# A change to a kernel

A Trainium2 kernel in raw Bass. Each change is traced through the code before it is run; then its result is given, and at the end why.

## The inputs

From the reference program:

~~~python
kernel_name = 'mk_seq_preln_d2_jaxref_r8_ab8d63'
~~~

The reference program's inputs, by name, type and shape:

~~~text
L0_attn_x: float32 [1, 1024, 256]
L0_attn_Wq: float32 [256, 256]
L0_attn_Wk: float32 [256, 256]
L0_attn_Wv: float32 [256, 256]
L0_attn_Wo: float32 [256, 256]
L0_ffn_w_gate_up: float32 [2048, 256]
L0_ffn_w_down: float32 [256, 1024]
L1_attn_wq: float32 [256, 2048]
L1_attn_wk: float32 [256, 512]
L1_attn_wv: float32 [256, 512]
L1_attn_wo: float32 [2048, 256]
L1_ffn_w_fc: float32 [1024, 256]
L1_ffn_w_proj: float32 [256, 1024]
~~~

## The kernel

This version passes the check below. Parts that the changes do not touch are left out, as marked.

~~~python
from contextlib import ExitStack
import concourse.bass as bass
from concourse import mybir
F32 = mybir.dt.float32
F32R = mybir.dt.float32r
F16 = mybir.dt.float16
BF16 = mybir.dt.bfloat16
ALU = mybir.AluOpType
ACT = mybir.ActivationFunctionType
AX = mybir.AxisListType
P = 128
BANK = 512
LN_EPS = 1e-5
BIT_EPS = 1e-6
Q_B = 128.0
MASKED = -1e30
def transformer_program(nc, x_in, wq_a, wk_a, wv_a, wo_a, w_gate_up, w_down,
                        wq_b, wk_b, wv_b, wo_b, w_fc, w_proj, cos_in, sin_in, out):
    T, C = x_in.shape[1], x_in.shape[2]
    NT = T // P
    KC = C // P
    F = w_down.shape[1]
    NF = F // P
    HEAD = 64
    NG = wk_b.shape[1] // HEAD
# ... lines 26 to 33 left out
    identf = sb("identf", 24, [P], F32)
# ... lines 35 to 53 left out
    wgu_nat = sb("wgu_nat", 64, [2 * NF, C], F32)
    wguT_hi = sb("wguT_hi", 80, [KC, 2 * F], F32R)
    wguT_lo = sb("wguT_lo", 96, [KC, 2 * F], F32R)
    wdnT_hi = sb("wdnT_hi", 112, [NF, C], F32R)
    wdnT_lo = sb("wdnT_lo", 120, [NF, C], F32R)
    silu = sb("silu", 128, [2, BANK], F32)
    h32 = sb("h32", 132, [3, BANK], F32)
    hT_hi = sb("hT_hi", 138, [2 * NF, BANK], F32R)
    hT_lo = sb("hT_lo", 170, [2 * NF, BANK], F32R)
    wfc_nat = sb("wfc_nat", 64, [NF, C], F32)
# ... lines 64 to 66 left out
    fcT = sb("fcT", 96.5, [NF, KC, P], F16)
    pjT = sb("pjT", 100.5, [KC, NF, P], F16)
# ... lines 69 to 76 left out
    KQ = 5 * HEAD
# ... lines 78 to 104 left out
    zT_hi = sb("zT_hi", 154, [2, NF, P], F16)
    zT_lo = sb("zT_lo", 158, [2, NF, P], F16)
# ... lines 107 to 129 left out
    with ExitStack() as ctx:
        PS = ctx.enter_context(nc.psum_tensor("PS", [P, 8 * BANK], F32))
        def bank(b, n=1):
            return PS[:, b * BANK:(b + n) * BANK]
# ... lines 134 to 179 left out
        roped_raw, rope_mul, rope_added = sem("roped_raw"), sem("rope_mul"), sem("rope_added")
        qkT_done, qk_hi_done, qk_lo_done = sem("qkT_done"), sem("qk_hi_done"), sem("qk_lo_done")
        scores_done, nmax_done, exp_done = sem("scores_done"), sem("nmax_done"), sem("exp_done")
        p_hi_done, p_lo_done = sem("p_hi_done"), sem("p_lo_done")
        pT_hi_landed = [sem(f"pT_hi_landed{b}") for b in range(3)]
        pT_lo_landed = [sem(f"pT_lo_landed{b}") for b in range(3)]
        pv_done, recip_done, norm_done = sem("pv_done"), sem("recip_done"), sem("norm_done")
        oT_done, oT_hi_done, oT_lo_done = sem("oT_done"), sem("oT_hi_done"), sem("oT_lo_done")
        wo_done = sem("wo_done")
        bit_step = sem("bit_step")
        y_centred, y_done = sem("y_centred"), sem("y_done")
        y_mean_done, gelu_scale_done, z_factor_done = sem("y_mean_done"), sem("gelu_scale_done"), sem("z_factor_done")
        fc_done, gelu_done = sem("fc_done"), sem("gelu_done")
        z_mean_done, z_centred, z_squares_done = sem("z_mean_done"), sem("z_centred"), sem("z_squares_done")
        z_var_done, z_rstd_done, z_done = sem("z_var_done"), sem("z_rstd_done"), sem("z_done")
        zT_done, zT_hi_done, zT_lo_done = sem("zT_done"), sem("zT_hi_done"), sem("zT_lo_done")
        pj_done, result_done = sem("pj_done"), sem("result_done")
        x_dram = x_in.rearrange("a (i p) c -> p (a i) c", p=P)
        out_dram = out.rearrange("a (i p) c -> p (a i) c", p=P)
        def rows(w):
            return w.rearrange("(c p) n -> p c n", p=P)
        STEPS = 8 * NG
        PV_LAG = 3
        def of_step(G):
            g, n = G // 8, G % 8
            if g == NG - 1:
                return g, n, n // 2 % 2, 2 * (n // 4) + n % 2
            return g, n, n // 4, n % 4
# ... lines 208 to 213 stand in the diff
            n = 2 * blocks(G, 0)
            return slice(n, 18) if part else slice(0, n)
        RAMP_JOBS = {0: ("", "v6", "v7"), 1: ("q1t0", "q1t1", "r0"), 2: ("r1", "r2", ""), 3: ("r3", "r4", ""),
                     4: ("kt0", "r5", "r6"), 5: ("", "r7", ""), 6: ("kt1", "q0t0", "q0t1"), 7: ("ot0", "", "ot1")}
        JOBS = {0: ("q1t0", "q1t1", "r0"), 1: ("r1", "r2", "ot2"), 2: ("r3", "r4", ""), 3: ("ot3", "r5", "r6"),
                4: ("kt0", "wo0", "r7"), 5: ("", "wo1", "kt1"), 6: ("q0t0", "wo2", "q0t1"), 7: ("ot0", "wo3", "ot1")}
        LAST_JOBS = {0: ("q1t0", "q1t1", ""), 1: ("", "", "ot2"), 2: ("", "", ""), 3: ("ot3", "wo1", ""),
                     4: ("wo2", "", ""), 5: ("ot0", "wo0", ""), 6: ("wo3", "", ""), 7: ("ot1", "po1", "po2")}
        LAST_WO = (1, 2, 0, 3)
        TAIL_TILES = (2, 3, 4, 5, 0, 1, 6, 7)
        def wo_count(gg, j):
            return 4 * gg + (LAST_WO.index(j) if gg >= NG - 2 else j) + 1
        def owner(G, name):
            g = G // 8
            if name[:2] == "wo" or name in ("ot2", "ot3"):
                return g - 1
            return g if name[:2] in ("ot", "q1", "po") or name[:1] == "v" else g + 1
        def job(G, slot):
            if not 0 <= G < STEPS:
                return ""
            name = (RAMP_JOBS if G < 8 else LAST_JOBS if G >= STEPS - 8 else JOBS)[G % 8][slot]
            return name if name and 0 <= owner(G, name) < NG else ""
        RING = []
        for G in range(STEPS):
            RING += [(G, job(G, 0))] if job(G, 0) else []
            RING += [(G, "pv")] if G >= PV_LAG else []
            RING += [(G, job(G, slot)) for slot in (1, 2) if job(G, slot)]
        RING += [(STEPS, "pv"), (STEPS + 1, "pv"), (STEPS, "ot2"), (STEPS + 2, "pv"), (STEPS + 2, "ot3"),
                 (STEPS + 2, "po0"), (STEPS + 2, "po3")] + [(STEPS + 3, f"pj{t}") for t in range(NT)]
        def side_bank(G, name):
            return 6 + RING.index((G, name)) % 2
# ... lines 245 to 247 left out
        HALVES = [slice(0, BANK), slice(BANK, 2 * BANK)]
# ... lines 249 to 268 left out
        def _(sp):
# ... lines 270 to 273 left out
            for j in range(2):
                sp.dma_start(wgu_nat[:, NF * j:NF * (j + 1), :],
                             rows(w_gate_up)[:, NF * j:NF * (j + 1), :]).then_inc(wgu_landed[j], 16)
# ... lines 277 to 290 left out
            sp.wait_ge(gate_up_done, 2 * NF)
            sp.dma_start(fcT[:].rearrange("p b q n -> p (b q) n"), tern[:, 0, :], transpose=True)\
              .then_inc(ternT_landed, 16)
            sp.dma_start(pjT[:].rearrange("p c i n -> p (c i) n"), tern[:, 1, :], transpose=True)\
# ... lines 295 to 304 left out
            for G in range(STEPS):
# ... lines 306 to 315 left out
        def _(pool):
            nc.gpsimd.memset(identf[:], 0.0).then_inc(const_step, 1)
            nc.gpsimd.memset(scratch[:], 0.0).then_inc(const_step, 1)
            pool.wait_ge(const_step, 2)
            nc.gpsimd.affine_select(out=identf[:], in_=identf[:], compare_op=ALU.not_equal, fill=1.0, base=0,
# ... lines 321 to 335 left out
            nc.gpsimd.tensor_copy(picked[:], identf[:])
# ... lines 337 to 346 left out
            def h_low(n):
                pool.wait_ge(h_hi_done, n + 1)
                nc.gpsimd.tensor_tensor(hT_lo[:, n, :], h32[:, n % 3, :], hT_hi[:, n, :].bitcast(F32),
                                        ALU.subtract).then_inc(h_lo_done, 1)
            for n in range(2 * NF):
# ... lines 352 to 354 left out
            def split_wkq_low(g):
                pool.wait_ge(wkq_hi_done, g + 1)
                nc.gpsimd.tensor_tensor(wkq_lo[:], wkq_nat[:], wkq_hi[:].bitcast(F32),
                                        ALU.subtract).then_inc(wkq_split, 1)
            def split_wo_low(g):
                pool.wait_ge(wo_hi_done, g + 1)
                k = g // (NG - 1)
                nc.gpsimd.tensor_tensor(wo_lo[k][:], wo_nat[k][:], wo_hi[k][:].bitcast(F32),
                                        ALU.subtract).then_inc(wo_split, 1)
# ... lines 364 to 373 left out
            def p_low(G, part):
                sl = part_cols(G, part)
                cols = slice(sl.start * P, sl.stop * P)
# ... lines 377 to 379 left out
                nc.gpsimd.tensor_tensor(p16_lo[G % 2][:, cols], probs[G % 2][:, cols], p16_hi[G % 2][:, cols],
                                        ALU.subtract).then_inc(p_lo_done, 1)
            pool.wait_ge(gate_up_done, 2 * NF)
# ... lines 383 to 389 left out
            for G in range(STEPS):
# ... lines 391 to 409 left out
            def y_centre(t):
                pool.wait_ge(moments_done, 3 * NT + t + 1)
                nc.gpsimd.tensor_scalar(y[:, t, :], x[:, TAIL_TILES[t], :], mean_of(3, t), None,
                                        ALU.subtract).then_inc(y_centred, 1)
            def z_mean(t):
                pool.wait_ge(gelu_done, t + 1)
                nc.gpsimd.tensor_scalar(bit[:, 9, t:t + 1], bit[:, 8, t:t + 1], -1.0 / F, None,
                                        ALU.mult).then_inc(z_mean_done, 1)
# ... lines 418 to 445 left out
        def _(act):
            def x_high(st, hf, c, b):
                act.wait_ge(xT_done, 4 * st + 2 * hf + c + 1)
                dst = (yT_hi if st == 3 else xnT_hi)[:, c, hf * BANK:(hf + 1) * BANK]
                nc.scalar.copy(dst, bank(b)).then_inc(xT_hi_done, 1)
            def w_high(k):
# ... lines 452 to 454 left out
                nc.scalar.copy(dst, src).then_inc(wT_hi_done, 1)
            act.wait_ge(chain_pe, 1)
            nc.scalar.copy(gram[:, 0, :], bank(0)[:, 0:C]).then_inc(chain_act, 1)
# ... lines 458 to 460 left out
            nc.scalar.copy(gram_wk[:, 0, :], bank(2)[:, 0:C]).then_inc(chain_act, 1)
            act.wait_ge(wvT_done, 1)
            nc.scalar.copy(wvT_a[:], bank(6).rearrange("p (c n) -> p c n", c=KC)).then_inc(wvT_kept, 1)
# ... lines 464 to 473 left out
            nc.scalar.copy(attn_wo[:, 0, :], bank(2)[:, 0:C]).then_inc(chain_act, 1)
# ... lines 475 to 477 left out
            nc.scalar.copy(mix_hi[:], two_chunks(0)).then_inc(chain_act, 1)
# ... lines 479 to 483 left out
            for n in range(2 * NF):
# ... lines 485 to 501 left out
                if n == 9:
                    act.wait_ge(wv_landed, 16)
                    nc.scalar.copy(wv_hi[:], wv_nat[:]).then_inc(wv_hi_done, 1)
                if n == 10:
                    act.wait_ge(csT_done, 1)
                    nc.scalar.copy(cs[:].rearrange("p t n -> p (t n)"), bank(6, 2)).then_inc(cs_kept, 1)
# ... lines 508 to 521 left out
            def split_wkq_high(g):
# ... lines 523 to 525 left out
                nc.scalar.copy(wkq_hi[:], wkq_nat[:]).then_inc(wkq_hi_done, 1)
            def split_wo_high(g):
                if g == NG - 1:
                    act.wait_ge(wo_last_landed, 16)
                    act.wait_ge(roped_raw, NT * NG)
                    nc.scalar.copy(wo_hi[1][:], wo_nat[1][:]).then_inc(wo_hi_done, 1)
# ... lines 532 to 535 left out
                nc.scalar.copy(wo_hi[0][:], wo_nat[0][:]).then_inc(wo_hi_done, 1)
# ... lines 537 to 541 left out
            def qk_high(which, par, half, b, index):
                act.wait_ge(qkT_done, index + 1)
                if which == "k":
                    nc.scalar.copy(k_hi[par][:, HALVES[half]], bank(b)).then_inc(qk_hi_done, 1)
                else:
                    nc.scalar.mul(q_hi[par][:, HALVES[half]], bank(b), Q_SCALE).then_inc(qk_hi_done, 1)
            def oT_high(gg, m, b):
                act.wait_ge(oT_done, 4 * gg + m + 1)
                nc.scalar.copy(o_cols(oT_hi, gg, m), bank(b).rearrange("p (a n) -> p a n", a=2)).then_inc(oT_hi_done, 1)
            def side(G, slot):
                name = job(G, slot)
                if name[:2] in ("q1", "q0"):
                    qk_high("q", int(name[1]), int(name[-1]), side_bank(G, name), qk_index(G, name))
                elif name[:2] == "kt":
                    qk_high("k", owner(G, name) % 2, int(name[-1]), side_bank(G, name), qk_index(G, name))
                elif name[:2] == "ot":
                    oT_high(owner(G, name), int(name[-1]), side_bank(G, name))
                elif name[:1] == "v":
                    v_high(int(name[-1]))
# ... lines 561 to 570 left out
            def p_high(G, part):
                sl = part_cols(G, part)
                cols = slice(sl.start * P, sl.stop * P)
# ... lines 574 to 576 left out
                nc.scalar.copy(p16_hi[G % 2][:, cols], probs[G % 2][:, cols]).then_inc(p_hi_done, 1)
# ... lines 578 to 595 left out
            for G in range(STEPS):
                g, n, p, r = of_step(G)
                side(G, 0)
                if G:
                    p_high(G - 1, 1)
                exp_unit(G, 0)
                exp_unit(G, 1)
                side(G, 1)
                exp_unit(G, 2)
                exp_unit(G, 3)
                side(G, 2)
                p_high(G, 0)
                if n == 5 and g + 2 < NG:
                    split_wkq_high(g + 2)
                if n == 0 and g + 2 < NG:
                    load_wkq(g + 2)
                if n == (0 if g == NG - 1 else 4):
                    load_wo(g)
                if n == (1 if g == NG - 1 else 2) and g:
                    split_wo_high(g - 1)
                if n == 3 and g == NG - 1:
                    split_wo_high(g)
            p_high(STEPS - 1, 1)
            act.wait_ge(moments_done, 3 * NT + 4)
            nc.scalar.activation(y_nmean, moments[:, 3, 0:8:2], ACT.Identity, scale=-1.0).then_inc(y_mean_done, 1)
            act.wait_ge(y_mean_done, 1)
            for t in range(4):
                nc.scalar.activation(y[:, t, :], x[:, TAIL_TILES[t], :], ACT.Identity,
                                     bias=y_nmean[:, t:t + 1]).then_inc(y_centred, 1)
# ... lines 625 to 631 stand in the diff
                if t >= 2:
                    act.wait_ge(z_squares_done, t - 1)
                nc.scalar.activation(gelu[:, t % 2, :], bank(2 * (t % 2), 2), ACT.Gelu, scale=bit[:, 3, t:t + 1],
                                     accum_out=bit[:, 8, t:t + 1]).then_inc(gelu_done, 1)
            def centre(t):
                act.wait_ge(z_mean_done, t + 1)
                if t >= 2:
                    act.wait_ge(zT_done, t - 1)
# ... lines 640 to 645 stand in the diff
                                     accum_out=bit[:, 10, t:t + 1]).then_inc(z_squares_done, 1)
            for c in range(KC):
                x_high(3, 0, c, 4 + c)
            oT_high(NG - 1, 2, side_bank(STEPS, "ot2"))
            gelu_of(0)
            centre(0)
            oT_high(NG - 1, 3, side_bank(STEPS + 2, "ot3"))
            squares(0)
            gelu_of(1)
            centre(1)
            squares(1)
            z_high(0)
            gelu_of(2)
            centre(2)
            gelu_of(3)
# ... lines 661 to 674 stand in the diff
                nc.vector.bn_stats(stats[:, 6 * i:6 * i + 6], x[:, i, :]).then_inc(stats_done, 1)
                dve.wait_ge(stats_done, st * NT + i + 1)
                nc.vector.bn_aggr(moments[:, st, 2 * i:2 * i + 2], stats[:, 6 * i:6 * i + 6]).then_inc(moments_done, 1)
            def normalise(st, i):
                dve.wait_ge(rstd_done, 4 * st + i // 2 + 1 if st < 2 else NT + i + 1)
                nc.vector.tensor_scalar(xn[:, i, :], x[:, i, :], mean_of(st, i), moments[:, st, 2 * i + 1:2 * i + 2],
                                        ALU.subtract, ALU.mult).then_inc(xn_done, 1)
            def x_low(st, hf, c, b):
                dve.wait_ge(xT_hi_done, 4 * st + 2 * hf + c + 1)
                sl = slice(hf * BANK, (hf + 1) * BANK)
                nc.vector.tensor_tensor(xnT_lo[:, c, sl], bank(b), xnT_hi[:, c, sl].bitcast(F32),
                                        ALU.subtract).then_inc(xT_lo_done, 1)
            for i in range(NT):
                if i % 2 == 0:
                    dve.wait_ge(x_landed[i // 2], 16)
                tile_moments(0, i)
                if i % 2 and i > 1:
                    normalise(0, i - 3)
                    normalise(0, i - 2)
            normalise(0, NT - 2)
            normalise(0, NT - 1)
            def w_low(k):
                dve.wait_ge(wT_hi_done, k + 1)
                if k < 8:
                    sl = slice((k // 2) * BANK, (k // 2 + 1) * BANK)
                    nc.vector.tensor_tensor(wguT_lo[:, k % 2, sl], bank(4 + k % 4), wguT_hi[:, k % 2, sl].bitcast(F32),
                                            ALU.subtract).then_inc(wT_lo_done, 1)
                else:
                    sl = slice(2 * (k - 8), 2 * (k - 7))
                    nc.vector.tensor_tensor(wdnT_lo[:, sl, :], bank(4 + k % 4).rearrange("p (i n) -> p i n", i=2),
                                            wdnT_hi[:, sl, :].bitcast(F32), ALU.subtract).then_inc(wT_lo_done, 1)
# ... lines 706 to 731 left out
            nc.vector.tensor_tensor(mix_lo[:], two_chunks(0), mix_hi[:].bitcast(F32),
                                    ALU.subtract).then_inc(chain_dve, 1)
# ... lines 734 to 772 left out
            def ternary(m):
# ... lines 774 to 778 left out
                nc.vector.scalar_tensor_tensor(out=tern[:, m, :], in0=nat, scalar=nthr[:, m:m + 1], in1=above[:],
                                               op0=ALU.is_lt, op1=ALU.subtract).then_inc(tern_done, 1)
            for n in range(2 * NF):
# ... lines 782 to 787 left out
                if n == 3:
# ... lines 789 to 792 left out
                    nc.vector.tensor_scalar(wv_diag[:], identf[:], wv_max, None, ALU.mult).then_inc(wv_diag_done, 1)
# ... lines 794 to 812 left out
                if n == 10:
                    dve.wait_ge(wv_hi_done, 1)
                    nc.vector.tensor_tensor(wv_lo[:], wv_nat[:], wv_hi[:].bitcast(F32),
                                            ALU.subtract).then_inc(wv_lo_done, 1)
# ... lines 817 to 830 left out
            def v_low(t):
                dve.wait_ge(v_hi_done, t + 1)
                nc.vector.scalar_tensor_tensor(out=v_lo[:, t, :].rearrange("p (g d) -> p g d", g=NG),
                                               in0=bank(V_BANK[t]).rearrange("p (g d) -> p g d", g=NG),
                                               scalar=v_scale, in1=v_hi[:, t, :, 0:HEAD], op0=ALU.mult,
                                               op1=ALU.subtract).then_inc(v_lo_done, 1)
            def rope_products(r, b):
# ... lines 838 to 845 left out
                turned = bank(b)[:, 0:KQ].rearrange("p (h two d) -> p h two d", h=5, two=2)[:, :, ::-1, :]
                sines = cs[:, t, HEAD:P].rearrange("p (two d) -> p two d", two=2).unsqueeze(1).broadcast_to(halves)
                nc.vector.tensor_tensor(t_sin[d][:].rearrange("p h (two d) -> p h two d", two=2), turned, sines,
                                        ALU.mult).then_inc(rope_mul, 1)
            def qk_low(which, par, half, b, index):
                dve.wait_ge(qk_hi_done, index + 1)
                if which == "k":
                    nc.vector.tensor_tensor(k_lo[par][:, HALVES[half]], bank(b), k_hi[par][:, HALVES[half]].bitcast(F32),
                                            ALU.subtract).then_inc(qk_lo_done, 1)
                else:
                    nc.vector.scalar_tensor_tensor(out=q_lo[par][:, HALVES[half]], in0=bank(b), scalar=Q_SCALE,
                                                   in1=q_hi[par][:, HALVES[half]].bitcast(F32), op0=ALU.mult,
                                                   op1=ALU.subtract).then_inc(qk_lo_done, 1)
# ... lines 859 to 904 left out
            def oT_low(gg, m, b):
                dve.wait_ge(oT_hi_done, 4 * gg + m + 1)
                nc.vector.tensor_tensor(o_cols(oT_lo, gg, m), bank(b).rearrange("p (a n) -> p a n", a=2),
                                        o_cols(oT_hi, gg, m).bitcast(F32), ALU.subtract).then_inc(oT_lo_done, 1)
# ... lines 909 to 914 left out
            def side(G, slot):
                name = job(G, slot)
                if name[:2] in ("q1", "q0"):
                    qk_low("q", int(name[1]), int(name[-1]), side_bank(G, name), qk_index(G, name))
                elif name[:2] == "kt":
                    qk_low("k", owner(G, name) % 2, int(name[-1]), side_bank(G, name), qk_index(G, name))
                elif name[:2] == "ot":
                    oT_low(owner(G, name), int(name[-1]), side_bank(G, name))
                elif name[:2] in ("wo", "po"):
                    j = int(name[-1])
                    add_out(wo_count(owner(G, name), j), j, side_bank(G, name))
                elif name[:1] == "r":
                    rope_products(NT * owner(G, name) + int(name[-1]), side_bank(G, name))
                elif name[:1] == "v":
                    v_low(int(name[-1]))
            for G in range(STEPS):
                side(G - 1, 2)
                row_max(G, 0)
                side(G, 0)
                if G >= PV_LAG:
                    normalise_o(G - PV_LAG, side_bank(G, "pv"))
                row_max(G, 1)
                side(G, 1)
            side(STEPS - 1, 2)
# ... lines 939 to 945 left out
            def add_last(j):
                add_out(wo_count(NG - 1, j), j, side_bank(STEPS + 2, f"po{j}"))
# ... lines 948 to 952 left out
                nc.vector.bn_aggr(moments[:, 3, 2 * t:2 * t + 2], stats[:, 6 * t:6 * t + 6]).then_inc(moments_done, 1)
            def y_centre(t):
                dve.wait_ge(moments_done, 3 * NT + t + 1)
                nc.vector.tensor_scalar(y[:, t, :], x[:, TAIL_TILES[t], :], mean_of(3, t), None,
                                        ALU.subtract).then_inc(y_centred, 1)
            def quantise(hf):
                tiles = slice(4 * hf, 4 * hf + 4)
                dve.wait_ge(y_centred, 4 * hf + 4)
                step(nc.vector.tensor_reduce(bit[:, 0, tiles], y[:, tiles, :], AX.X, ALU.max,
                                             apply_absolute_value=True))
                step(nc.vector.tensor_scalar(bit[:, 1, tiles], bit[:, 0, tiles], 1.0 / Q_B, None, ALU.mult))
                step(nc.vector.reciprocal(bit[:, 2, tiles], bit[:, 1, tiles]))
                for t in range(4 * hf, 4 * hf + 4):
                    nc.vector.tensor_scalar(y[:, t, :], y[:, t, :], bit[:, 2, t:t + 1], Q_B, ALU.mult,
                                            ALU.min).then_inc(y_done, 1)
            def gelu_scale(hf):
                tiles = slice(4 * hf, 4 * hf + 4)
                dve.wait_ge(rstd_done, 2 * NT + hf + 1)
                nc.vector.scalar_tensor_tensor(out=bit[:, 3, tiles], in0=bit[:, 1, tiles], scalar=ngam[:, 0:1],
                                               in1=rstds[:, tiles, 1], op0=ALU.mult,
                                               op1=ALU.mult).then_inc(gelu_scale_done, 1)
            def y_low(hf, b):
                for c in range(KC):
                    dve.wait_ge(xT_hi_done, 12 + 2 * hf + c + 1)
                    sl = slice(hf * BANK, (hf + 1) * BANK)
                    nc.vector.scalar_tensor_tensor(out=yT_lo[:, c, sl], in0=bank(b + c), scalar=-Q_B,
                                                   in1=yT_hi[:, c, sl], op0=ALU.max,
# ... lines 980 to 987 stand in the diff
                dve.wait_ge(pj_done, t + 1)
                i = TAIL_TILES[t]
                nc.vector.scalar_tensor_tensor(out=x[:, i, :], in0=bank(side_bank(STEPS + 3, f"pj{t}"))[:, 0:C],
                                               scalar=bit[:, 7, t:t + 1], in1=x[:, i, :], op0=ALU.mult,
                                               op1=ALU.add).then_inc(result_done, 1)
            def quantise_z(t):
                dve.wait_ge(z_centred, t + 1)
                step(nc.vector.tensor_reduce(bit[:, 4, t:t + 1], z[:, t % 2, :], AX.X, ALU.max,
                                             apply_absolute_value=True))
                step(nc.vector.tensor_scalar(bit[:, 5, t:t + 1], bit[:, 4, t:t + 1], 1.0 / Q_B, None, ALU.mult))
                step(nc.vector.reciprocal(bit[:, 6, t:t + 1], bit[:, 5, t:t + 1]))
                nc.vector.tensor_scalar(z[:, t % 2, :], z[:, t % 2, :], bit[:, 6, t:t + 1], Q_B, ALU.mult,
                                        ALU.min).then_inc(z_done, 1)
            for t in range(4):
                tail_moments(t)
            normalise_o(STEPS - 3, side_bank(STEPS, "pv"))
            quantise(0)
            normalise_o(STEPS - 2, side_bank(STEPS + 1, "pv"))
            y_low(0, 4)
            gelu_scale(0)
            oT_low(NG - 1, 2, side_bank(STEPS, "ot2"))
            normalise_o(STEPS - 1, side_bank(STEPS + 2, "pv"))
            oT_low(NG - 1, 3, side_bank(STEPS + 2, "ot3"))
            quantise_z(0)
            add_last(0)
            tail_moments(4)
            tail_moments(5)
            add_last(3)
            tail_moments(6)
# ... lines 1017 to 1032 stand in the diff
        def _(pe):
            def product(dst, pairs):
                for n, (lhsT, rhs) in enumerate(pairs):
                    last = nc.tensor.matmul(dst, lhsT, rhs, start=n == 0, stop=n == len(pairs) - 1)
                return last
            def three(lhs, rhs):
                return [(lhs[0], rhs[0]), (lhs[1], rhs[0]), (lhs[0], rhs[1])]
            def x_transposes(st, hf, first_bank):
                src = y if st == 3 else xn
                for c in range(KC):
                    for q in range(4):
                        i = 4 * hf + q
                        if c == 0 and st == 1:
                            pe.wait_ge(xn_done, NT + i + 1)
                        elif c == 0 and st > 1:
                            pe.wait_ge(y_done if st == 3 else xn_done, (0 if st == 3 else st * NT) + i + 1)
                        last = nc.tensor.transpose(bank(first_bank + 2 * hf + c)[:, q * P:(q + 1) * P],
                                                   src[:, i, c * P:(c + 1) * P], identf[:])
                    last.then_inc(xT_done, 1)
            for i in range(NT):
                pe.wait_ge(xn_done, i + 1)
                for m in range(KC):
                    last = nc.tensor.matmul(bank(m)[:, 0:C], xn[:, i, m * P:(m + 1) * P], xn[:, i, :], start=i == 0,
                                            stop=i == NT - 1)
                    if i == NT - 1:
                        last.then_inc(chain_pe, 1)
            pe.wait_ge(const_ready, 1)
            x_transposes(0, 0, 4)
            def w_transposes(k):
# ... lines 1062 to 1069 left out
                elif k < 8:
# ... lines 1071 to 1073 left out
                for q in range(4):
                    src = wgu_nat[:, 4 * (k // 2) + q, (k % 2) * P:(k % 2 + 1) * P] if k < 8 else \
                        wdn_nat[:, q % 2, (2 * (k - 8) + q // 2) * P:(2 * (k - 8) + q // 2 + 1) * P]
                    last = nc.tensor.transpose(bank(4 + k % 4)[:, q * P:(q + 1) * P], src, identf[:])
                last.then_inc(wT_done, 1)
# ... lines 1079 to 1087 left out
            for f in range(KC):
                for c in range(KC):
                    last = nc.tensor.transpose(bank(6)[:, f * C + c * P:f * C + (c + 1) * P],
                                               wv_a_sb[:, c, f * P:(f + 1) * P], identf[:])
            last.then_inc(wvT_done, 1)
# ... lines 1093 to 1112 left out
            for j in range(4):
                for t in (2 * j, 2 * j + 1):
                    tok = slice(t * P, (t + 1) * P)
                    last = product(bank(j)[:, (t % 2) * C:(t % 2 + 1) * C],
                                   [pr for c in range(KC) for pr in
                                    three((xnT_hi[:, c, tok], xnT_lo[:, c, tok]), (mix_hi[:, c, :], mix_lo[:, c, :]))])
                last.then_inc(mixed_done, 1)
            pe.wait_ge(wT_lo_done, 8)
            x_transposes(1, 0, 4)
            def gate_up(n):
                hf, ft = n // NF, n % NF
# ... lines 1124 to 1127 left out
                tok = slice(hf * BANK, (hf + 1) * BANK)
                for half in range(2):
                    ft_s = slice(half * F + ft * P, half * F + (ft + 1) * P)
                    dst = bank(2 * (n % 2) + half)
                    for c in range(KC):
                        if ft == 0 and half == 0:
# ... lines 1134 to 1136 left out
                    for c in range(KC):
                        if ft == 0 and half == 0:
                            pe.wait_ge(xT_lo_done, 4 + 2 * hf + c + 1)
                        last = nc.tensor.matmul(dst, wguT_hi[:, c, ft_s], xnT_lo[:, c, tok], start=False,
                                                stop=c == KC - 1)
                last.then_inc(gate_up_done, 1)
            def down(j):
# ... lines 1144 to 1148 left out
                for t in (2 * j, 2 * j + 1):
                    tok = slice((t % 4) * P, (t % 4 + 1) * P)
                    dst = bank(4 + j)[:, (t % 2) * C:(t % 2 + 1) * C]
                    for i in range(NF):
                        if t % 4 == 0:
                            pe.wait_ge(h_lo_done, hf * NF + i + 1)
                        for k, (h, w) in enumerate(three((hT_hi[:, hf * NF + i, tok], hT_lo[:, hf * NF + i, tok]),
                                                         (wdnT_hi[:, i, :], wdnT_lo[:, i, :]))):
                            last = nc.tensor.matmul(dst, h, w, start=i == 0 and k == 0, stop=i == NF - 1 and k == 2)
                last.then_inc(down_done, 1)
            for n in range(2 * NF):
# ... lines 1160 to 1172 left out
                if n == 9:
                    pe.wait_ge(rope_landed, 32)
                    for t in range(NT):
                        last = nc.tensor.transpose(bank(6, 2)[:, t * P:(t + 1) * P], rope_nat[:, t * P:(t + 1) * P],
                                                   identf[:])
                    last.then_inc(csT_done, 1)
# ... lines 1179 to 1186 left out
            def rope_project(r, b):
                if r % NT == 0:
                    pe.wait_ge(wkq_split, r // NT + 1)
                tok = slice((r % NT) * P, (r % NT + 1) * P)
# ... lines 1191 to 1193 left out
            def values(t):
                tok = slice(t * P, (t + 1) * P)
# ... lines 1196 to 1198 left out
            def qk_transposes(which, gg, half, b):
                first = {"k": 0, "q0": P, "q1": 2 * P}[which]
                pe.wait_ge(rope_added, NT * gg + 4 * (half + 1))
                for q in range(4):
                    last = nc.tensor.transpose(bank(b)[:, q * P:(q + 1) * P], roped[:, 4 * half + q, first:first + P],
                                               identf[:])
                last.then_inc(qkT_done, 1)
# ... lines 1206 to 1239 left out
            def scores(G, part):
# ... lines 1241 to 1248 left out
                rows_of = (slice(0, HEAD), slice(HEAD, P))
                q_cols = slice(i * P, (i + 1) * P)
# ... lines 1251 to 1260 left out
                for c0, w in pieces:
                    ends = c0 + w == width
                    at = offset + c0
                    cols = slice(c0, c0 + max(w, 256))
                    dst = [bank(SCORE_BANK[part][a] + at // BANK)[:, at % BANK:at % BANK + max(w, 256)] for a in range(2)]
                    pairs = ((q_hi[p], k_hi[g % 2]), (q_lo[p], k_hi[g % 2]), (q_hi[p], k_lo[g % 2]))
                    for m, (q, k) in enumerate(pairs):
                        for a in range(2):
                            last = nc.tensor.matmul(dst[a], q[rows_of[a], q_cols], k[rows_of[a], cols],
                                                    start=m == 0 and not (part == 0 and ends),
                                                    stop=m == 2 and not (part == 1 and ends), skip_group_check=True)
                if part == 1:
                    last = mask(False, True)
                last.then_inc(scores_done, 1)
            def pv(G, b):
# ... lines 1276 to 1278 left out
                for pT, landed in ((pT_hi, pT_hi_landed), (pT_lo, pT_lo_landed)):
                    pe.wait_ge(landed[buf], 16 * turn)
                    for part in range(2):
                        n, c = blocks(G, part), part_cols(G, part).start
                        for a in range(2):
                            u = (2 * part + a) * (HEAD + 1)
                            for j in range(n):
                                p_block = pT[buf][:, c + a * n + j, :]
                                last = nc.tensor.matmul(o[:, u:u + HEAD + 1], p_block, v_hi[:, j, g, :], start=first,
# ... lines 1288 to 1292 left out
                last.then_inc(pv_done, 1)
            def o_transposes(gg, m, b):
# ... lines 1295 to 1297 left out
                for at, (i, G, part) in enumerate(tiles):
                    o = o32[G % 4][:, 2 * part:2 * part + 2, :].rearrange("p u d -> p (u d)")
                    last = nc.tensor.transpose(bank(b)[:, at * P:(at + 1) * P], o, identf[:])
                last.then_inc(oT_done, 1)
            def out_project(gg, j, b):
# ... lines 1303 to 1305 left out
                for t in (2 * j, 2 * j + 1):
                    tok = slice(t * P, (t + 1) * P)
                    last = product(bank(b)[:, (t % 2) * C:(t % 2 + 1) * C],
                                   [pr for p in range(2) for pr in
                                    three((oT_hi[:, p, tok], oT_lo[:, p, tok]), (hi[:, p, :], lo[:, p, :]))])
                last.then_inc(wo_done, 1)
            def emptied(G, name):
                if name[:1] == "v":
                    pe.wait_ge(v_lo_done, int(name[-1]) + 1)
                elif name == "pv":
                    pe.wait_ge(norm_done, G - PV_LAG + 1)
                elif name[:2] in ("wo", "po"):
                    pe.wait_ge(x_added, 8 + wo_count(owner(G, name) if G < STEPS else NG - 1, int(name[-1])))
                elif name[:2] == "pj":
                    pe.wait_ge(result_done, int(name[-1]) + 1)
                elif name[:2] == "ot":
                    pe.wait_ge(oT_lo_done, 4 * (owner(G, name) if G < STEPS else NG - 1) + int(name[-1]) + 1)
                elif name[:1] == "r":
                    pe.wait_ge(rope_mul, NT * owner(G, name) + int(name[-1]) + 1)
                else:
                    pe.wait_ge(qk_lo_done, qk_index(G, name) + 1)
            def side(G, name):
                if not name:
                    return
                index = RING.index((G, name))
                if index >= 2:
                    emptied(*RING[index - 2])
                elif name == "v7":
                    pe.wait_ge(v_lo_done, 6)
                b = side_bank(G, name)
                if name[:1] == "v":
                    values(int(name[-1]))
                elif name == "pv":
                    pv(G - PV_LAG, b)
                elif name[:2] in ("wo", "po"):
                    out_project(owner(G, name) if G < STEPS else NG - 1, int(name[-1]), b)
                elif name[:2] == "pj":
                    pj(int(name[-1]), b)
                elif name[:2] == "ot":
                    o_transposes(owner(G, name) if G < STEPS else NG - 1, int(name[-1]), b)
                elif name[:1] == "r":
                    rope_project(NT * owner(G, name) + int(name[-1]), b)
                else:
                    qk_transposes(name[:-2], owner(G, name), int(name[-1]), b)
            def fc(t):
                if t == 0:
                    pe.wait_ge(ternT_landed, 32)
                if t >= 2:
                    pe.wait_ge(gelu_done, t - 1)
                pe.wait_ge(xT_lo_done, 14 if t < 4 else 16)
                tok = slice(t * P, (t + 1) * P)
                for n in range(2):
                    cols = slice(n * NF // 2, (n + 1) * NF // 2)
                    last = product(bank(2 * (t % 2) + n), [(yT[:, c, tok], fcT[:, cols, c, :])
                                                           for c in range(KC) for yT in (yT_hi, yT_lo)])
# ... lines 1361 to 1376 stand in the diff
                side(G, job(G, 0))
                if G >= PV_LAG:
                    side(G, "pv")
                side(G, job(G, 1))
                side(G, job(G, 2))
            side(STEPS, "pv")
            pe.wait_ge(exp_done, 4 * STEPS)
            side(STEPS + 1, "pv")
            x_transposes(3, 0, 4)
            side(STEPS, "ot2")
            fc(0)
            side(STEPS + 2, "pv")
            side(STEPS + 2, "ot3")
            fc(1)
            side(STEPS + 2, "po0")
            side(STEPS + 2, "po3")
# ... lines 1393 to 1406 stand in the diff
    import numpy as np
    freqs = (np.float32(10000.0) ** (-np.arange(0, head, 2, dtype=np.float32) / np.float32(head))).astype(np.float32)
    theta = np.outer(freqs, np.arange(tokens, dtype=np.float32)).astype(np.float32)
    cos = np.cos(theta).astype(np.float32)
    sin = np.sin(theta).astype(np.float32)
    return (np.ascontiguousarray(np.concatenate([cos, cos] * heads)),
            np.ascontiguousarray(np.concatenate([-sin, sin] * heads)))
def kernel(**inputs):
    import numpy as np
    import concourse.bacc as bacc
    from concourse import mybir as _mybir
    from concourse.bass_utils import run_bass_kernel_spmd
    nc = bacc.Bacc("TRN2", target_bir_lowering=False, num_devices=1)
    cos, sin = rope_tables(1024, 64, 2)
    arrays = {name: np.ascontiguousarray(inputs[name]) for name in _INS}
    arrays["rope_cos"], arrays["rope_sin"] = cos, sin
    args = [nc.dram_tensor(n, a.shape, _mybir.dt.from_np(a.dtype), kind="ExternalInput").ap() for n, a in arrays.items()]
    out = nc.dram_tensor("out_0", (1, 1024, 256), F32, kind="ExternalOutput").ap()
    transformer_program(nc, *args, out)
    r = run_bass_kernel_spmd(nc, [arrays], core_ids=[0])
    return r.results[0]["out_0"]
~~~

## The check

Each version is built for the chip and then run in the instruction-level simulator with its race detector on. The run must end, and the outputs must be finite and agree with the reference within bounds. A version can fail by a data race, a semaphore race, a deadlock, NaN or inf, wrong values, a read of memory that it has not written, or a refusal by the build. The simulator fills memory that was never written with NaN and refuses most reads of bytes that still belong to an earlier tile.

## Change 1, to the kernel above

~~~diff
--- before.py
+++ after.py
@@ -208,6 +208,8 @@
         def blocks(G, part):
             r = of_step(G)[3]
             return 4 - r if part else 5 + r
+        def z_bank(t):
+            return {NT - 2: 0, NT - 1: 2}.get(t, 4)
         def q_tile(G, part):
             return blocks(G, part) - 1
         def part_cols(G, part):
@@ -625,7 +627,13 @@
             nc.scalar.activation(col(58), s_sum[:, 0:1], ACT.Gelu)
             def z_high(t):
                 act.wait_ge(zT_done, t + 1)
-                nc.scalar.copy(zT_hi[:, t % 2], bank(4, 2).rearrange("p (i n) -> p i n", i=NF)).then_inc(zT_hi_done, 1)
+                nc.scalar.copy(zT_hi[:, t % 2], bank(z_bank(t), 2).rearrange("p (i n) -> p i n", i=NF))\
+                  .then_inc(zT_hi_done, 1)
+            def last_z_high(k):
+                half = slice(k * NF // 2, (k + 1) * NF // 2)
+                act.wait_ge(zT_done, NT + k)
+                nc.scalar.copy(zT_hi[:, (NT - 1) % 2, half], bank(z_bank(NT - 1) + k).rearrange("p (i n) -> p i n", n=P))\
+                  .then_inc(zT_hi_done, 1)
             def gelu_of(t):
                 act.wait_ge(fc_done, t + 1)
                 act.wait_ge(gelu_scale_done, t // 4 + 1)
@@ -640,6 +648,7 @@
                 nc.scalar.activation(z[:, t % 2, :], gelu[:, t % 2, :], ACT.Identity,
                                      bias=bit[:, 9, t:t + 1]).then_inc(z_centred, 1)
             def squares(t):
+                act.wait_ge(z_mean_done, t + 1)
                 if t:
                     act.wait_ge(z_squares_done, t)
                 nc.scalar.activation(square[:], gelu[:, t % 2, :], ACT.Square, bias=bit[:, 9, t:t + 1],
@@ -661,14 +670,20 @@
             squares(2)
             for c in range(KC):
                 x_high(3, 1, c, 2 + c)
+            squares(3)
             z_high(1)
-            for t in range(3, NT):
+            for t in range(3, NT - 1):
                 centre(t)
-                if t + 1 < NT:
-                    gelu_of(t + 1)
+                gelu_of(t + 1)
                 z_high(t - 1)
-                squares(t)
-            z_high(NT - 1)
+                if 3 < t < NT - 2:
+                    squares(t)
+            centre(NT - 1)
+            z_high(NT - 2)
+            squares(NT - 2)
+            squares(NT - 1)
+            last_z_high(0)
+            last_z_high(1)
         @block.vector
         def _(dve):
             def tile_moments(st, i):
@@ -980,8 +995,16 @@
                                                    op1=ALU.subtract).then_inc(xT_lo_done, 1)
             def z_low(t):
                 dve.wait_ge(zT_hi_done, t + 1)
-                nc.vector.scalar_tensor_tensor(out=zT_lo[:, t % 2], in0=bank(4, 2).rearrange("p (i n) -> p i n", i=NF),
+                nc.vector.scalar_tensor_tensor(out=zT_lo[:, t % 2],
+                                               in0=bank(z_bank(t), 2).rearrange("p (i n) -> p i n", i=NF),
                                                scalar=-Q_B, in1=zT_hi[:, t % 2], op0=ALU.max,
+                                               op1=ALU.subtract).then_inc(zT_lo_done, 1)
+            def last_z_low(k):
+                half = slice(k * NF // 2, (k + 1) * NF // 2)
+                dve.wait_ge(zT_hi_done, NT + k)
+                nc.vector.scalar_tensor_tensor(out=zT_lo[:, (NT - 1) % 2, half],
+                                               in0=bank(z_bank(NT - 1) + k).rearrange("p (i n) -> p i n", n=P),
+                                               scalar=-Q_B, in1=zT_hi[:, (NT - 1) % 2, half], op0=ALU.max,
                                                op1=ALU.subtract).then_inc(zT_lo_done, 1)
             def result(t):
                 dve.wait_ge(z_factor_done, t + 1)
@@ -1017,16 +1040,17 @@
             tail_moments(7)
             y_centre(6)
             y_centre(7)
+            z_low(0)
             quantise(1)
             quantise_z(1)
-            z_low(0)
             y_low(1, 2)
             gelu_scale(1)
             for t in range(2, NT):
                 quantise_z(t)
                 z_low(t - 1)
                 result(t - 2)
-            z_low(NT - 1)
+            last_z_low(0)
+            last_z_low(1)
             result(NT - 2)
             result(NT - 1)
         @block.tensor
@@ -1361,16 +1385,38 @@
                 last.then_inc(fc_done, 1)
             def z_transposes(t):
                 pe.wait_ge(z_done, t + 1)
-                if t >= 1:
+                if z_bank(t) != 4:
+                    pe.wait_ge(gelu_done, t + 1)
+                elif t >= 1:
                     pe.wait_ge(zT_lo_done, t)
                 for i in range(NF):
-                    last = nc.tensor.transpose(bank(4, 2)[:, i * P:(i + 1) * P], z[:, t % 2, i * P:(i + 1) * P],
-                                               identf[:])
-                last.then_inc(zT_done, 1)
+                    turned = nc.tensor.transpose(bank(z_bank(t), 2)[:, i * P:(i + 1) * P], z[:, t % 2, i * P:(i + 1) * P],
+                                                 identf[:])
+                    if i == NF - 1 or t == NT - 1 and i == NF // 2 - 1:
+                        turned.then_inc(zT_done, 1)
             def pj(t, b):
                 pe.wait_ge(zT_lo_done, t + 1)
                 product(bank(b)[:, 0:C], [(zT[:, t % 2, i, :], pjT[:, :, i, :])
                                           for i in range(NF) for zT in (zT_hi, zT_lo)]).then_inc(pj_done, 1)
+            def pj_high(t):
+                b = side_bank(STEPS + 3, f"pj{t}")
+                emptied(STEPS + 3, f"pj{t - 2}")
+                for i in range(NF):
+                    if t < NT - 1:
+                        pe.wait_ge(zT_hi_done, t + 1)
+                    else:
+                        pe.wait_ge(zT_hi_done, NT + 2 * i // NF)
+                    nc.tensor.matmul(bank(b)[:, 0:C], zT_hi[:, t % 2, i, :], pjT[:, :, i, :], start=i == 0, stop=False)
+            def pj_low(t):
+                b = side_bank(STEPS + 3, f"pj{t}")
+                for i in range(NF):
+                    if t < NT - 1:
+                        pe.wait_ge(zT_lo_done, t + 1)
+                    else:
+                        pe.wait_ge(zT_lo_done, NT + 2 * i // NF)
+                    last = nc.tensor.matmul(bank(b)[:, 0:C], zT_lo[:, t % 2, i, :], pjT[:, :, i, :], start=False,
+                                            stop=i == NF - 1)
+                last.then_inc(pj_done, 1)
             for G in range(STEPS):
                 scores(G, 0)
                 scores(G, 1)
@@ -1393,14 +1439,21 @@
             z_transposes(0)
             fc(2)
             fc(3)
+            side(STEPS + 3, "pj0")
             pe.wait_ge(gelu_done, 4)
             x_transposes(3, 1, 0)
-            for t in range(1, NT):
+            z_transposes(1)
+            fc(4)
+            for t in range(2, NT - 1):
                 z_transposes(t)
                 side(STEPS + 3, f"pj{t - 1}")
                 if t + 3 < NT:
                     fc(t + 3)
-            side(STEPS + 3, f"pj{NT - 1}")
+            pj_high(NT - 2)
+            z_transposes(NT - 1)
+            pj_low(NT - 2)
+            pj_high(NT - 1)
+            pj_low(NT - 1)
 _INS = ["L0_attn_x", "L0_attn_Wq", "L0_attn_Wk", "L0_attn_Wv", "L0_attn_Wo", "L0_ffn_w_gate_up", "L0_ffn_w_down",
         "L1_attn_wq", "L1_attn_wk", "L1_attn_wv", "L1_attn_wo", "L1_ffn_w_fc", "L1_ffn_w_proj"]
 def rope_tables(tokens, head, heads):
~~~

### Trace

1. Hunks in order.
- `z_bank(t)`: tile 6 to banks 0,1, tile 7 to banks 2,3, all others to 4,5.
- ACT: `z_high` reads through `z_bank`; new `last_z_high(k)` copies half of tile 7 into `zT_hi`, waiting `zT_done`.
- ACT: `squares` gains a wait on `z_mean_done`.
- ACT tail: `squares(3)` moves before `z_high(1)`, `squares(6)` moves after `centre(7)`, and tile 7 is split.
- DVE: `z_low` through `z_bank`; new `last_z_low(k)`.
- DVE tail: `z_low(0)` moves before `quantise(1)`; two halves end the sequence.
- PE: `z_transposes` waits `gelu_done` for tiles 6 and 7, with an extra `zT_done` increment for tile 7; new `pj_high` and `pj_low`.
- PE tail: `pj0` goes before `x_transposes(3, 1, 0)`; tiles 6 and 7 are rolled out.

2. Sizes. T is 1024, so NT = 8; C is 256, so KC = 2. The old `bank(4, 2)` viewed as `(i n)` with i=NF and 128-column transposes gives NF = 8. Half of tile 7 is 4 blocks × 128 = 512 columns, exactly one bank. `half` is 0:4 or 4:8, and `rearrange(..., n=P)` of one bank gives [P, 4, P], matching `zT_hi[:, 1, half]`. ACT and DVE may read PSUM, and they write SBUF here, so the operands are legal.

3. Do the counts on `zT_done` agree? Tiles 0 to 6 give one each, at i = 7, for a total of 7. Tile 7 gives 8 at i = 3 and 9 at i = 7. `last_z_high` waits `NT + k`, that is 8 and 9. The `zT_hi_done` count gets `z_high(0)`, `(1)`, then 2..5 from the loop t = 3..6, then 6: seven. The halves make 8 and 9. DVE gives `z_low(0)`, then 1..6 from t = 2..7: seven, and halves 8 and 9. `NT + 2 * i // NF` is 8 for i = 0..3 and 9 for i = 4..7. All agree, and each semaphore has one incrementing engine.

4. Can tile 6 land on live data in banks 0,1? Their last user is `fc(6)`, on bank 2*(6%2) = 0, read by `gelu_of(6)`. `pe.wait_ge(gelu_done, t + 1)` waits 7, which is `gelu_of(6)` finished. Tile 7 in banks 2,3 follows `fc(7)` and waits 8. The other user of 2,3, `x_transposes(3, 1, 0)`, was read by `y_low(1, 2)`; `fc(4)` waited `xT_lo_done` 16 well before. Closed.

5. Do two engines meet in one bank during the halves? After i = 3, ACT reads bank 2 while PE writes bank 3. After the first high, DVE reads bank 2 while ACT reads bank 3. The Trainium skill's PSUM page makes the collision one of bank × quadrant, so different banks are clean. `last_z_low(0)` starts only at `zT_hi_done` 8, after ACT left bank 2. `z_low(6)` reads banks 0,1, where nothing else runs.

6. The removed wait: tiles 6 and 7 skip `zT_lo_done`. What else did it order? `z_high(6)` overwrites `zT_hi[0]`, read by `z_low(4)` and `pj4`. PE issues `pj4`, which waits `zT_lo_done` 5, at t = 5, before `z_transposes(6)`; matmuls complete in program order, as the Trainium skill's TensorE page states, so `zT_done` 7 covers both. `last_z_high` overwrites `zT_hi[1]`, read by `z_low(5)` and `pj5`; `pj5` waits `zT_lo_done` 6 and runs in t = 6, before `z_transposes(7)`. `zT_lo` slots follow the same chain through `zT_hi_done`.

7. `pj_high(6)` and `pj_low(6)` straddle `z_transposes(7)`. Could the open group lose its bits? Its bank is 6 or 7; the transposes write 2,3, and a `first_mm` clears only its own bank. `pj_high(7)` starts in the other side bank, after `pj_low(6)`. First high has `start=i == 0`, last low has `stop`. Bank reuse: `emptied(..., "pj4")` waits `result_done` 5, issued by DVE at t = 6; `pj5` waits 6, at t = 7. Both precede the last lows, so no cycle.

8. `pj0` early: RING places `po0` two before it, so it waits `x_added`, given by `add_last(0)`, ahead of `z_low(0)` on DVE. It also waits `zT_lo_done` 1: `z_low(0)` ← `z_high(0)` ← `z_transposes(0)`, already issued. ACT reaches `z_high(0)` after `squares(1)`, which needs `fc(1)` and `z_mean(1)`. The printed chain closes; Pool's order ahead of `z_mean(1)` is left out.

9. ACT moves: does `gelu_of(5)` still respect `centre(3)`, now that `squares(3)` comes earlier? `gelu_of(5)` waits `z_squares_done` 4, which no longer covers `centre(3)`. But `centre(4)` before it waits `z_mean_done` 5, which follows `gelu_done` 5, from `gelu_of(4)`, issued after `centre(3)` on ACT's strict FIFO. Closed. `gelu_of(6)` and `(7)` wait 5 and 6, from `squares(4)` and `squares(5)`, each after its own `centre`. The early `squares(3)` reads `bit[:, 9, 3]`, written by Pool; the new `act.wait_ge(z_mean_done, t + 1)` covers it.

10. Could `squares(6)` after `centre(7)` deadlock? `gelu_of(7)` needs `z_squares_done` 6, which `squares(5)` at t = 5 gives. `centre(7)` needs `zT_done` 6 and `z_mean_done` 8. Pool's `z_mean(7)` itself waits only `gelu_done` 8. If Pool issued work for tile 6 needing `z_squares_done` 7 ahead of `z_mean(7)`, this would lock; Pool's sequence (lines 418 to 445) is left out. No printed line sets up that cycle. DVE does not: `result(5)` needs `z_factor_done` 6, which rests on `squares(5)`, and `result(6)` follows everything else.

11. Steady loop, t = 4: PE does `z_transposes(4)` (`z_done` 5, `zT_lo_done` 4), `pj3`, `fc(7)` (`gelu_done` 6). ACT gives `gelu_of(5)` at its t = 4 after `centre(4)`, which needs `zT_done` 3. DVE `quantise_z(4)` then `z_low(3)`, from `z_high(3)` at ACT t = 4. No wait points forward.

12. Weighing. Banks, counts and slot reuse close on printed lines. The riskiest new access is tile 7's transposes into banks 2,3, closed by `pe.wait_ge(gelu_done, t + 1)`. The residual risk is a deadlock through Pool's unprinted order around `z_mean(7)`. The forecast is a pass.

Verdict before the run: it passes the check (chance of passing: 80 in 100).

### Result

The version passed the check. It also gave the right result on a Trainium2 chip.

## Why change 1 passed

A near version failed with a data race:

~~~text
RaceCondition: Single-core race (core 0)
READ(bit_144) without proper synchronization with prior op WRITE(bit_144) which is Pool instruction #347, but this READ is only synchronized with Pool instructions through #344.
Prior Instruction I-1194 :  PL TensorScalarPtr wait:S[gelu_done]>=4 out=[dt.float32@bit_144_set+75:[[88, 128], [1, 1]]] in=[dt.float32@bit_144_set+67:[[88, 128], [1, 1]], -0.0009765625] op0=AluOpType.mult reverse0=False op1=AluOpType.bypass reverse1=False apply_transpose=False is_tensor_scalar_addr=False is_scalar_tensor_tensor=False is_tensor_tensor_scan=False negate_second_output=False  update:S[z_mean_done]++1
[cut]
~~~

From that version to this one:

~~~diff
--- before.py
+++ after.py
@@ -649,4 +649,5 @@
                                      bias=bit[:, 9, t:t + 1]).then_inc(z_centred, 1)
             def squares(t):
+                act.wait_ge(z_mean_done, t + 1)
                 if t:
                     act.wait_ge(z_squares_done, t)
~~~

The change moves `squares(3)` ahead of `centre(3)` on ACT. `squares(t)` reads its bias from `bit[:, 9, t:t + 1]`, which Pool's `z_mean(t)` writes. In the kernel before, `centre(3)` came first, and its `act.wait_ge(z_mean_done, t + 1)` waited for 4, which protected the later `squares(3)` on the same engine. After the move, only the new `act.wait_ge(z_mean_done, t + 1)` in `squares` does so.

The near version lacks that line. The message names the Pool write: `wait:S[gelu_done]>=4` makes it `z_mean(3)`, and offset 75 is 9 × 8 + 3, that is `bit[:, 9, 3]`; the source, 67, is 8 × 8 + 3. The factor -0.0009765625 is -1/1024, the printed `-1.0 / F`. The message does not name the reader; likely it is `squares(3)`, the only use of that column issued before `centre(3)`'s wait. "Only synchronized with Pool instructions through #344" fits the last Pool order known to ACT being older than #347. The rule comes from the message and the code: a read of another engine's write needs a wait, direct or through a chain of waits, that orders it after that write. `squares(6)`, also moved, already stands behind the wait for 8 in `centre(NT - 1)`.

The trace in hindsight. Step 9 decided it: it names `squares(3)` reading `bit[:, 9, 3]` from Pool and quotes the wait that closes it. Step 12 ranked tile 7's transposes as riskiest instead; the near version shows the bias read was the nearer break.

Step 10 has one false phrase: "`result(6)` follows everything else". `result(NT - 1)`, which is `result(7)`, comes after it on DVE; the conclusion of the step is unaffected. The recounted semaphore values in steps 3, 4, 6, 7 and 11 hold, and -1/1024 confirms NF = 8.

Steps 8 and 10 left Pool's order open, and step 10's link from `z_factor_done` to `squares(5)` rests on left-out lines. The pass settles that neither order deadlocks.

To carry over. When an operation is moved ahead of a neighbour on the same engine, list the waits that neighbour made on its behalf, and check that each operand written by another engine is still waited for before the moved read.
